# A change to a kernel

A Trainium2 kernel in raw Bass for eight cores. Each change is traced through the code before it is run; then its result is given, and at the end why.

## The inputs

From the reference program:

~~~python
kernel_name = 'mk_recurrent_d1_jaxref_r8_1c3831'
~~~

The reference program's inputs, by name, type and shape, before any split over the cores:

~~~text
L0_attn_x: float32 [32, 256, 128]
L0_attn_rel_pos: float32 [16, 256]
L0_attn_in_proj_w: float32 [384, 128]
L0_attn_in_proj_b: float32 [384]
L0_attn_out_w: float32 [128, 128]
L0_attn_out_b: float32 [128]
L0_attn_w1: float32 [512, 128]
L0_attn_b1: float32 [512]
L0_attn_w2: float32 [128, 512]
L0_attn_b2: float32 [128]
L0_attn_ln1_g: float32 [128]
L0_attn_ln1_b: float32 [128]
L0_attn_ln2_g: float32 [128]
L0_attn_ln2_b: float32 [128]
L0_ffn_W_r: float32 [128, 128]
L0_ffn_W_k: float32 [128, 128]
L0_ffn_W_v: float32 [128, 128]
L0_ffn_mu_r: float32 [128]
L0_ffn_mu_k: float32 [128]
~~~

## The kernel

This version passes the check below. Parts that the changes do not touch are left out, as marked.

~~~python
from contextlib import ExitStack
import numpy as np
import concourse.bass as bass
from concourse import mybir
CORES = 8
ALL_BATCHES, SEQ, EMB, HEADS = 32, 256, 128, 16
BATCHES = ALL_BATCHES // CORES
PAIRS = BATCHES // 2
LAST, LATE = BATCHES - 1, BATCHES - 2
HEAD_DIM = EMB // HEADS
TILE = 128
TT = SEQ // TILE
HIDDEN = 4 * EMB
FT = HIDDEN // TILE
EPS = 1e-5
BOTH_SCALE, BOTH_OFFSET = 1 + EPS, EPS * EPS
MASKED = -1e30
QSCALE = HEAD_DIM ** -0.5
HALF = HEADS // 2
GROUP = 4
ROWS = 32
GROUPS = HEADS // GROUP
ALL_GROUPS = BATCHES * GROUPS
WHOLE_GROUPS = LAST * GROUPS
SCORES = TILE + SEQ
UNITS = 3
PARTS = 6
PART_UNITS = 2
QUERY_ORDER = (1, 0)
SQUARE = 32
TURN_LAG = 1
VALUE_LAG = 2
THIRD_BY_VECTOR = (1, 4, 8, 11)
HELD = 4
WARM_PRODUCTS = 11
C_ID = 0
C_WQ = C_ID + EMB
C_WK_ATT = C_WQ + EMB
C_BQ = C_WK_ATT + EMB
C_BK = C_BQ + 1
# ... lines 41 to 44 left out
C_MR = C_L2 + 1
C_MK = C_MR + 1
C_BV = C_MK + 1
C_B1 = C_BV + 1
C_MASK = C_B1 + FT
C_MIX = C_MASK + GROUPS
C_WV_ATT = C_MIX
C_WR = C_WV_ATT + EMB
C_WK = C_WR + EMB
C_WV = C_WK + EMB
C_MLP = C_WV + EMB
C_WO = C_MLP
C_W1 = C_WO + EMB
C_W2 = C_W1 + HIDDEN
C_BO = C_W2 + HIDDEN
C_B2 = C_BO + EMB
C_ALL = C_B2 + EMB
F32 = mybir.dt.float32
BF16 = mybir.dt.bfloat16
ALU = mybir.AluOpType
ACT = mybir.ActivationFunctionType
def group_heads(grp):
    return [grp // 2 * HALF + 2 * j + grp % 2 for j in range(GROUP)]
def first_step(b):
    return (b + 1) * GROUPS - 1 + VALUE_LAG
def gated_block(nc, x, consts, rel_qk, out):
    with ExitStack() as ctx:
        def sb(name, shape, dt=F32):
            return ctx.enter_context(nc.sbuf_tensor(name, shape, dt))
        def sem(name):
            return ctx.enter_context(nc.semaphore(name))
# ... lines 76 to 87 left out
        negmean = sb("negmean", [128, BATCHES, TT])
        xn0 = sb("xn0", [128, BATCHES, TT, EMB])
        xh = sb("xh", [128, 2, TT, EMB])
        xn0T = sb("xn0T", [128, BATCHES, SEQ + 1])
        xn1T = sb("xn1T", [128, BATCHES, SEQ])
        vst = sb("vst", [128, BATCHES, TT, HEADS, 32])
# ... lines 94 to 125 left out
        bank = {name: ctx.enter_context(nc.psum_tensor(name, [128, 512], F32))
                for name in ("psS0", "psS1", "psS2", "psS3", "psB0", "psB1", "psP", "psQ")}
        s_x = [sem(f"s_xin{b}") for b in range(BATCHES)]
        s_cqk, s_cmix, s_cmlp = sem("s_cqk"), sem("s_cmix"), sem("s_cmlp")
        s_relA = [sem(f"s_relA{grp}") for grp in range(GROUPS)]
        s_bq, s_fill, s_vfill, s_idle = sem("s_bq"), sem("s_fill"), sem("s_vfill"), sem("s_idle")
        s_stats, s_mv, s_lna, s_rstd = sem("s_stats"), sem("s_mv"), sem("s_lna"), sem("s_rstd")
        s_negmean, s_xh = sem("s_negmean"), sem("s_xh")
        s_xn0 = [sem(f"s_xnorm{b}") for b in range(BATCHES)]
        s_xhps, s_xn0ps, s_xn1T, s_xn0T = sem("s_xhps"), sem("s_xn0ps"), sem("s_xn1T"), sem("s_xn0T")
        s_qps, s_kaps, s_q = sem("s_qps"), sem("s_kaps"), sem("s_q")
        s_kT, s_first, s_km = sem("s_kT"), sem("s_first"), sem("s_km")
# ... lines 138 to 163 left out
        def col(c):
            return cst[:, c:c + 1]
        def spread(c):
            return cst[:, c:c + EMB].unsqueeze(1).to_broadcast([128, TT, EMB])
        def thirds(g):
            by_vector = sum(done <= g for done in THIRD_BY_VECTOR)
            return (s_again2, by_vector) if g in THIRD_BY_VECTOR else (s_less2, g + 1 - by_vector)
        def chains(s):
            return [(b, s - first_step(b)) for b in range(LAST) if -2 <= s - first_step(b) <= 1]
        def part_tiles(m):
            if m < GROUPS:
                return [(m, 1, slice(0, SEQ))]
            first = 2 * (m - GROUPS)
            return [(first + w, 0, slice(w * TILE, (w + 1) * TILE)) for w in range(2)]
        def part_score(m):
            flat = score[:].rearrange("p a g s -> p (a g s)")
            size = GROUP * SEQ
            return flat[:, m % 3 * size:(m % 3 + 1) * size].rearrange("p (g s) -> p g s", g=GROUP)
        def part_prob(m, i):
            n = PART_UNITS * m + i
            return prob[:, n // UNITS, n % UNITS]
        def part_rel(grp, j, t):
            return relA[:, GROUP * grp + j, SEQ - (t + 1) * TILE:SEQ]
        def head_index(grp, j):
            return (WHOLE_GROUPS + grp) * GROUP + j
        XH_BANK = ["psB0", "psQ", "psP", "psP"]
        XN0_BANK = ["psP", "psQ", "psP", "psP"]
        QK_BANK = [None, "psQ", "psB1", "psB1"]
        V_BANK = ["psP", "psP"]
        MIX_K_BANK = ["psP", "psP"]
        MIX_R_BANK = ["psQ", "psB1"]
        MIX_Y_BANK = ["psQ", "psB1"]
        BIAS_BANK = "psQ"
        ATTEND_BANK = ["psP", "psQ", "psP"]
        MIDDLE_BANK = ["psP", "psP", "psP"]
        UP_BANK = [("psP", "psQ"), ("psP", "psQ"), ("psS1", "psS2")]
        DOWN_BANK = ["psP", "psP", "psP"]
        TILE_ATTEND_BANK = {1: "psS0", 0: "psS3"}
        TILE_MIDDLE_BANK = {1: "psS0", 0: "psQ"}
        TILE_UP_BANK = {1: ("psB0", "psB1"), 0: ("psS2", "psS0")}
        TILE_DOWN_BANK = {1: "psS1", 0: "psS3"}
        def q_source(b):
            return bank["psQ" if b == 0 else QK_BANK[b]][:, 0:SEQ]
        def k_source(b):
            return bank["psB1"][:, 0:SEQ] if b == 0 else bank[QK_BANK[b]][:, SEQ:2 * SEQ]
        block = ctx.enter_context(nc.Block())
        @block.sync
        def _(sp):
            xv = x.rearrange("b (t p) e -> b p t e", p=TILE)
            ov = out.rearrange("b (t p) e -> b p t e", p=TILE)
            def load_x(b):
                sp.dma_start(xin[:, b], xv[b]).then_inc(s_x[b], 16)
            def load_rel(grp):
                rows = slice(grp * GROUP, (grp + 1) * GROUP)
                sp.dma_start(relA[:, rows], rel_qk[:, rows]).then_inc(s_relA[grp], 16)
            def store_out(b):
                sp.wait_ge(s_yo[b], 1)
                sp.dma_start(ov[b], yo[:, b % 2]).then_inc(s_out[b], 16)
            def store_half(k, t):
                sp.wait_ge(s_halves, k + 1)
                sp.dma_start(ov[LAST, :, t], yo[:, LAST % 2, t]).then_inc(s_out[LAST], 16)
            load_x(0)
            sp.dma_start(cst[:, 0:C_MIX], consts[:, 0:C_MIX]).then_inc(s_cqk, 16)
            load_x(1)
            load_rel(0)
            load_x(2)
            load_x(3)
            sp.dma_start(cst[:, C_MIX:C_MLP], consts[:, C_MIX:C_MLP]).then_inc(s_cmix, 16)
            for grp in range(1, GROUPS):
                load_rel(grp)
            sp.dma_start(cst[:, C_MLP:C_ALL], consts[:, C_MLP:C_ALL]).then_inc(s_cmlp, 16)
            for b in range(LAST):
                store_out(b)
            for k, t in enumerate(QUERY_ORDER):
                store_half(k, t)
            for b in range(BATCHES):
                sp.wait_ge(s_out[b], 16 * TT if b == LAST else 16)
        @block.gpsimd
        def _(pool):
            def power(b0, b1, n):
                pool.wait_ge(s_lna, n)
                nc.gpsimd.tensor_tensor(rstd[:, :, b0:b1], lna[:, :, b0:b1], neghalf[:, :, b0:b1],
                                        ALU.pow).then_inc(s_rstd, 1)
            def norm0(b):
                pool.wait_ge(s_rstd, min(b + 2, 4))
                pool.wait_ge(s_negmean, min(b + 1, 3))
                for t in range(TT):
                    ins = nc.gpsimd.tensor_scalar(xn0[:, b, t], xin[:, b, t], negmean[:, b, t:t + 1],
                                                  rstd[:, 0, b, t:t + 1], ALU.add, ALU.mult)
                ins.then_inc(s_xn0[b], 1)
            def keys_apart(b):
                first = 0 if b else 1
                pool.wait_ge(s_kT, b + 1)
                shape = [128, GROUPS - first, SEQ]
                nc.gpsimd.tensor_tensor(kM[:, b, first:GROUPS], kT[:, b].unsqueeze(1).to_broadcast(shape),
                                        cst[:, C_MASK + first:C_MASK + GROUPS].unsqueeze(2).to_broadcast(shape),
                                        ALU.mult).then_inc(s_km, 1)
            def differences(p):
                pool.wait_ge(s_xn0T, 2 * p + 2)
                if p:
                    pool.wait_ge(s_xk, p)
                    pool.wait_ge(s_xr, p)
                both = slice(2 * p, 2 * p + 2)
                nc.gpsimd.tensor_tensor(dx[:], xn0T[:, both, 1:SEQ + 1], xn0T[:, both, 0:SEQ],
                                        ALU.subtract).then_inc(s_dx, 1)
            def square(p):
                pool.wait_ge(s_krelu, p + 1)
                nc.gpsimd.tensor_tensor(krelu[:], krelu[:], krelu[:], ALU.mult).then_inc(s_kact, 1)
            def less_max(g):
                pool.wait_ge(s_max, GROUP * g + 2)
                for t, keys in enumerate((slice(0, TILE), slice(TILE, SCORES))):
                    rows = score[:, g % 2, 0:2, keys]
                    top = negmax[:, GROUP * g:GROUP * g + 2, t].unsqueeze(2).to_broadcast(list(rows.shape))
                    ins = nc.gpsimd.tensor_tensor(rows, top, rows, ALU.subtract)
                ins.then_inc(s_less01, 1)
# ... lines 279 to 286 left out
            def tile_power(k, t):
                pool.wait_ge(s_tvar, k + 1)
                nc.gpsimd.tensor_tensor(lnb[:, 1, t:t + 1], lnb[:, 0, t:t + 1], neghalf[:, 0, 0, 0:1],
                                        ALU.pow).then_inc(s_tln, 1)
            def residual(b):
                pool.wait_ge(s_bo, 1)
                pool.wait_ge(s_xn0[b], 1)
                if b:
                    pool.wait_ge(s_x1, TT * b)
                bias = bo[:].unsqueeze(1).to_broadcast([128, TT, EMB])
                nc.gpsimd.tensor_tensor(xb[:], xn0[:, b], bias, ALU.add).then_inc(s_xb, 1)
            def power2(b):
                pool.wait_ge(s_var2, b + 1)
                nc.gpsimd.tensor_tensor(lnb[:, 1], lnb[:, 0], neghalf[:, 0, 0], ALU.pow).then_inc(s_ln2, 1)
            def norm2(b):
                nc.gpsimd.tensor_scalar(lnb[:, 2], mv2[:, :, 0], -1.0, 1.0, ALU.mult, ALU.mult).then_inc(s_mean2, 1)
                pool.wait_ge(s_ln2, b + 1)
                pool.wait_ge(s_mean2, b + 1)
                if b:
                    pool.wait_ge(s_x2Tps, b)
                for t in range(TT):
                    ins = nc.gpsimd.tensor_scalar(xh2[:, t], x1[:, b % 2, t], lnb[:, 2, t:t + 1],
                                                  lnb[:, 1, t:t + 1], ALU.add, ALU.mult)
                ins.then_inc(s_xh2, 1)
            def without_down(b):
                pool.wait_ge(s_cmlp, 16)
                if b < LAST:
                    pool.wait_ge(s_x1, TT * (b + 1))
                else:
                    pool.wait_ge(s_tx1, TT)
                nc.gpsimd.tensor_tensor(x1b[:], x1[:, b % 2], spread(C_B2), ALU.add).then_inc(s_x1b, 1)
# ... lines 318 to 323 left out
            def finish(b):
                pool.wait_ge(s_gy, b + 1)
                pool.wait_ge(s_base, b + 1)
                if b >= 2:
                    pool.wait_ge(s_out[b - 2], 16)
                nc.gpsimd.tensor_tensor(yo[:, b % 2], gy[:], base[:, b % 2], ALU.add).then_inc(s_yo[b], 1)
            nc.gpsimd.memset(neghalf[:], -0.5).then_inc(s_fill, 1)
            nc.gpsimd.memset(xn0T[:, :, 0:1], 0.0).then_inc(s_fill, 1)
            nc.gpsimd.memset(vst[:, 1:BATCHES], 0.0).then_inc(s_fill, 1)
            pool.wait_ge(s_fill, 3)
            pool.wait_ge(s_vfill, 1)
            for i in (1, 0):
                pool.wait_ge(s_lna, 1)
                nc.gpsimd.tensor_tensor(rstd[:, i, 0], lna[:, i, 0], neghalf[:, i, 0], ALU.pow).then_inc(s_rstd, 1)
            for gg in range(2):
                column = vst[:].rearrange("p s t (m g) w -> p (s t m) g w", g=2)[:, :, gg, 16 + 8 * gg:17 + 8 * gg]
                nc.gpsimd.memset(column, 1.0).then_inc(s_fill, 1)
            power(1, 2, 2)
            norm0(1)
            pool.wait_ge(s_cqk, 16)
            keys_apart(0)
            for s in range(WHOLE_GROUPS):
                if s in (6, 10):
                    keys_apart(s // GROUPS + 1)
                if s in (7, 11):
                    power2(s // GROUPS - 1)
                    norm2(s // GROUPS - 1)
                less_max(s)
                if s == 0:
                    power(2, BATCHES, 3)
                if s == 1:
                    norm0(2)
                    norm0(3)
                if s == 2:
                    differences(0)
                    keys_apart(1)
                if s == 5:
                    square(0)
                if s == 7:
                    differences(1)
                if s == 8:
                    without_down(0)
                if s == 11:
                    square(1)
                if s in (5, 9):
                    residual(s // GROUPS - 1)
            part_less_max(0)
            without_down(1)
            finish(0)
            part_less_max(1)
            residual(LATE)
            part_less_max(2)
            finish(1)
            part_less_max(3)
            power2(LATE)
            part_less_max(4)
            part_less_max(5)
            norm2(LATE)
            residual(LAST)
            without_down(LATE)
            for k, t in enumerate(QUERY_ORDER):
                tile_power(k, t)
            without_down(LAST)
            finish(LATE)
        @block.scalar
        def _(act):
            def turned(b):
                act.wait_ge(s_xhps, b + 1)
                if b:
                    act.wait_ge(s_xn0ps, b + 1)
                nc.scalar.activation(xn1T[:, b], bank[XH_BANK[b]][:, 0:SEQ], ACT.Identity, scale=col(C_G1),
                                     bias=col(C_L1)).then_inc(s_xn1T, 1)
            def turned0(b):
                act.wait_ge(s_fill, 2)
                act.wait_ge(s_xn0ps, b + 1)
                nc.scalar.activation(xn0T[:, b, 1:SEQ + 1], bank[XN0_BANK[b]][:, SEQ:2 * SEQ],
                                     ACT.Copy).then_inc(s_xn0T, 1)
            def queries(b):
                act.wait_ge(s_qps, b + 1)
                if b:
                    act.wait_ge(s_kaps, b + 1)
                nc.scalar.activation(qT[:, b], q_source(b), ACT.Identity, scale=QSCALE, bias=bqs[:]).then_inc(s_q, 1)
            def keys(b):
                nc.scalar.activation(kT[:, b], k_source(b), ACT.Identity, bias=col(C_BK)).then_inc(s_kT, 1)
            def values(p):
                act.wait_ge(s_vps, p + 1)
                dst = vst[:, 2 * p:2 * p + 2].rearrange("p s t h w -> p (s t h w)")
                dst = bass.AP(dst.tensor, dst.offset,
                              [list(dst.ap[0]), [64, 2 * TT * HEADS // 2], [32 + HEAD_DIM, 2], [1, HEAD_DIM]])
                nc.scalar.activation(dst, bank[V_BANK[p]][:].rearrange("p (m g w) -> p m g w", g=2, w=HEAD_DIM),
                                     ACT.Copy).then_inc(s_v, 1)
            def relu_k(p):
                act.wait_ge(s_kps, p + 1)
                if p:
                    act.wait_ge(s_yps, p)
                nc.scalar.activation(krelu[:], bank[MIX_K_BANK[p]][:], ACT.Relu, scale=0.5).then_inc(s_krelu, 1)
            def tanh_r(p):
                act.wait_ge(s_rps, p + 1)
                nc.scalar.activation(thr[:, p], bank[MIX_R_BANK[p]][:], ACT.Tanh, scale=0.5).then_inc(s_thr, 1)
            def tanh_y(p):
                act.wait_ge(s_y2, p + 1)
                if p:
                    act.wait_ge(s_gate, p)
                nc.scalar.activation(thy[:], thr[:, p], ACT.Tanh).then_inc(s_thy, 1)
            def less_max(g, j, done):
                n = GROUP * g + j
                act.wait_ge(s_max, n + 1)
                for t, keys in enumerate((slice(0, TILE), slice(TILE, SCORES))):
                    rows = score[:, g % 2, j, keys]
                    ins = nc.scalar.activation(rows, rows, ACT.Identity, scale=-1.0, bias=negmax[:, n, t:t + 1])
                ins.then_inc(done, 1)
            def exponentiate(g, i):
                act.wait_ge(s_turned, UNITS * g + i + 1)
                if g >= HELD:
                    act.wait_ge(s_pv, g // 2 - 1)
                nc.scalar.activation(prob[:, g % HELD, i], bank[f"psB{i % 2}"][:], ACT.Exp).then_inc(s_prob, 1)
            def take_middle(b):
                act.wait_ge(s_x2Tps, b + 1)
                if b:
                    act.wait_ge(s_upps, 2 * b)
                nc.scalar.activation(xmT[:], bank[MIDDLE_BANK[b]][:, 0:SEQ], ACT.Identity, scale=col(C_G2),
                                     bias=col(C_L2)).then_inc(s_xmT, 1)
# ... lines 446 to 454 left out
            def part_less_max(m, j):
                act.wait_ge(s_pmax, GROUP * m + j + 1)
                for grp, t, keys in part_tiles(m):
                    rows = part_score(m)[:, j, keys]
                    n = head_index(grp, j)
                    ins = nc.scalar.activation(rows, rows, ACT.Identity, scale=-1.0, bias=negmax[:, n, t:t + 1])
                ins.then_inc(s_pless23, 1)
            def part_exponentiate(m, i):
                act.wait_ge(s_pturned, PART_UNITS * m + i + 1)
                act.wait_ge(s_pv, (WHOLE_GROUPS - HELD + (PART_UNITS * m + i) // UNITS) // 2 + 1)
                nc.scalar.activation(part_prob(m, i), bank[f"psB{i}"][:], ACT.Exp).then_inc(s_pprob, 1)
            def tile_middle(k, t):
                act.wait_ge(s_upps, 2 * LAST)
                act.wait_ge(s_tmid, k + 1)
                nc.scalar.activation(xmT[:, t * TILE:(t + 1) * TILE], bank[TILE_MIDDLE_BANK[t]][:, 0:TILE], ACT.Identity,
                                     scale=col(C_G2), bias=col(C_L2)).then_inc(s_txmT, 1)
            def tile_hidden(k, t):
                act.wait_ge(s_dnps, LAST)
                act.wait_ge(s_tup, 2 * k + 1)
                for i in range(2):
                    ins = nc.scalar.activation(hT[:, i, t * TILE:(t + 1) * TILE],
                                               bank[TILE_UP_BANK[t][0]][:, i * TILE:(i + 1) * TILE], ACT.Relu,
                                               bias=col(C_B1 + i))
                ins.then_inc(s_th, 1)
            act.wait_ge(s_fill, 1)
            nc.scalar.activation(warm[:], neghalf[:, 0, 0, 0:1], ACT.Exp)
            act.wait_ge(s_cqk, 16)
            turned(0)
            act.wait_ge(s_bq, 1)
            queries(0)
            act.wait_ge(s_kaps, 1)
            act.wait_ge(s_first, 1)
            keys(0)
            for s in range(WHOLE_GROUPS):
                g = s - TURN_LAG
                if s == 0:
                    turned0(0)
                    turned(1)
                    turned0(1)
                if s == 4:
                    turned(3)
                    turned0(3)
                if s == 5:
                    tanh_r(0)
                if s == 6:
                    queries(2)
                    keys(2)
                if s == 8:
                    take_middle(0)
                if s == 9:
                    hidden(0, 1)
                if s == 10:
                    queries(3)
                    keys(3)
                if g >= 0:
                    exponentiate(g, 0)
                    if s == 10:
                        relu_k(1)
                    exponentiate(g, 1)
                if s == 1:
                    queries(1)
                    keys(1)
                if s == 8:
                    tanh_y(0)
                if s not in THIRD_BY_VECTOR:
                    less_max(s, 2, s_less2)
                if s == 1:
                    act.wait_ge(s_fill, 5)
                    values(0)
                if s == 4:
                    relu_k(0)
                if s == 8:
                    hidden(0, 0)
                if g >= 0 and s % 2 == 0:
                    exponentiate(g, 2)
                less_max(s, 3, s_less3)
                if s % 2 == 1:
                    exponentiate(g, 2)
                if s == 2:
                    turned(2)
                    turned0(2)
                if s == 5:
                    values(1)
            g = WHOLE_GROUPS - 1
            tanh_r(1)
            take_middle(1)
            exponentiate(g, 0)
            exponentiate(g, 1)
            part_less_max(0, 2)
            hidden(1, 0)
            exponentiate(g, 2)
            part_less_max(0, 3)
            hidden(1, 1)
            for m in range(1, PARTS - 1):
                part_exponentiate(m - 1, 0)
                part_exponentiate(m - 1, 1)
                part_less_max(m, 2)
                part_less_max(m, 3)
                if m == 1:
                    tanh_y(1)
# ... lines 555 to 568 left out
        def _(dve):
            def token_stats(b):
                dve.wait_ge(s_x[b], 16)
                for t in range(TT):
                    ins = nc.vector.bn_stats(stats[:, b, t], xin[:, b, t])
                ins.then_inc(s_stats, 1)
            def token_means(b):
                dve.wait_ge(s_stats, b + 1)
                for t in range(TT):
                    ins = nc.vector.bn_aggr(mv[:, b, t], stats[:, b, t])
                ins.then_inc(s_mv, 1)
            def norm_args(b0, b1):
                dve.wait_ge(s_mv, b1)
                v = mv[:, b0:b1, :, 1]
                nc.vector.tensor_scalar(lna[:, 1, b0:b1], v, BOTH_SCALE, BOTH_OFFSET, ALU.mult, ALU.add)
                nc.vector.tensor_scalar(lna[:, 0, b0:b1], v, EPS, None, ALU.add).then_inc(s_lna, 1)
                nc.vector.tensor_scalar(negmean[:, b0:b1], mv[:, b0:b1, :, 0], -1.0, None,
                                        ALU.mult).then_inc(s_negmean, 1)
            def norm1(b):
                if b >= 2:
                    dve.wait_ge(s_xhps, b - 1)
                for t in range(TT):
                    ins = nc.vector.tensor_scalar(xh[:, b % 2, t], xin[:, b, t], mv[:, b, t, 0:1],
                                                  rstd[:, 1, b, t:t + 1], ALU.subtract, ALU.mult)
                ins.then_inc(s_xh, 1)
            def first_keys(g0, g1):
                dve.wait_ge(s_kaps, 1)
                shape = [128, g1 - g0, SEQ]
                nc.vector.scalar_tensor_tensor(out=kM[:, 0, g0:g1], in0=k_source(0).unsqueeze(1).to_broadcast(shape),
                                               scalar=col(C_BK),
                                               in1=cst[:, C_MASK + g0:C_MASK + g1].unsqueeze(2).to_broadcast(shape),
                                               op0=ALU.add, op1=ALU.mult).then_inc(s_first, 1)
            def mix(p, dst, c, done, used):
                both = slice(2 * p, 2 * p + 2)
                dve.wait_ge(s_dx, p + 1)
                if p:
                    dve.wait_ge(used, p)
                nc.vector.scalar_tensor_tensor(out=dst[:], in0=dx[:], scalar=col(c), in1=xn0T[:, both, 0:SEQ],
                                               op0=ALU.mult, op1=ALU.add).then_inc(done, 1)
            def product(p):
                dve.wait_ge(s_yps, p + 1)
                dve.wait_ge(s_thr, p + 1)
                nc.vector.scalar_tensor_tensor(out=thr[:, p], in0=thr[:, p], scalar=1.0, in1=bank[MIX_Y_BANK[p]][:],
                                               op0=ALU.add, op1=ALU.mult).then_inc(s_y2, 1)
            def gates(p):
                dve.wait_ge(s_thy, p + 1)
                nc.vector.scalar_tensor_tensor(out=gate[:, 2 * p:2 * p + 2].rearrange("p b n -> p (b n)"), in0=thy[:],
                                               scalar=1.0, in1=thr[:, p], op0=ALU.add, op1=ALU.mult).then_inc(s_gate, 1)
            def row_max(n):
# ... lines 618 to 622 left out
                dve.wait_ge(s_sps, n + 1)
                for t, keys in enumerate((slice(0, TILE), slice(TILE, SCORES))):
                    ins = nc.vector.tensor_tensor_reduce(
                        out=score[:, g % 2, j, keys], in0=bank[f"psS{j}"][:, keys],
# ... lines 627 to 629 left out
            def less_max(g, j, done):
                n = GROUP * g + j
                dve.wait_ge(s_max, n + 1)
                for t, keys in enumerate((slice(0, TILE), slice(TILE, SCORES))):
                    ins = nc.vector.scalar_tensor_tensor(
                        out=score[:, g % 2, j, keys], in0=bank[f"psS{j}"][:, keys], scalar=negmax[:, n, t:t + 1],
                        in1=relA[:, n % HEADS, SEQ - (t + 1) * TILE:SEQ], op0=ALU.add, op1=ALU.add)
                ins.then_inc(done, 1)
            def turn_heads(b, u):
                dve.wait_ge(s_pv, 2 * b + u + 1)
                nc.vector.transpose(heads[:, u].rearrange("p n i g w -> p (n i g w)"),
                                    bank["psQ"][:, 0:SEQ]).then_inc(s_heads, 1)
            def normalise(b, u):
                dve.wait_ge(s_heads, 2 * b + u + 1)
                nc.vector.reciprocal(rsum[:, u], heads[:, u, :, 1, :, 0]).then_inc(s_rsum, 1)
                dve.wait_ge(s_rsum, 2 * b + u + 1)
                nc.vector.tensor_tensor(
                    on[:, :, u], heads[:, u, :, 0],
                    rsum[:, u].unsqueeze(3).to_broadcast([128, SEQ // SQUARE, 2, HEAD_DIM]), ALU.mult).then_inc(s_on, 1)
            def turn_back(b):
                dve.wait_ge(s_on, 2 * b + 2)
                if b:
                    dve.wait_ge(s_attps, b)
                nc.vector.transpose(onT[:], on[:].rearrange("p n u g w -> p (n u g w)")).then_inc(s_onT, 1)
            def add_biases():
                dve.wait_ge(s_bvps, 1)
                nc.vector.tensor_tensor(bo[:], bank[BIAS_BANK][:, 0:EMB], cst[:, C_BO:C_BO + EMB],
                                        ALU.add).then_inc(s_bo, 1)
            def middle_stats(b):
                dve.wait_ge(s_attps, b + 1)
                dve.wait_ge(s_xb, b + 1)
                if b >= 2:
                    dve.wait_ge(s_x1b, b - 1)
                for t in range(TT):
                    nc.vector.tensor_tensor(x1[:, b % 2, t], bank[ATTEND_BANK[b]][:, t * EMB:(t + 1) * EMB],
                                            xb[:, t], ALU.add).then_inc(s_x1, 1)
                for t in range(TT):
                    dve.wait_ge(s_x1, TT * b + t + 1)
                    nc.vector.bn_stats(stats2[:, t], x1[:, b % 2, t]).then_inc(s_st2, 1)
                if b:
                    dve.wait_ge(s_xh2, b)
                for t in range(TT):
                    dve.wait_ge(s_st2, TT * b + t + 1)
                    ins = nc.vector.bn_aggr(mv2[:, t], stats2[:, t])
                ins.then_inc(s_mv2, 1)
                dve.wait_ge(s_mv2, b + 1)
                nc.vector.tensor_scalar(lnb[:, 0], mv2[:, :, 1], EPS, None, ALU.add).then_inc(s_var2, 1)
# ... lines 677 to 698 left out
            def tile_heads(k, t):
                blocks = slice(t * TILE // SQUARE, (t + 1) * TILE // SQUARE)
                dve.wait_ge(s_tpv, 2 * k + 2)
                nc.vector.transpose(heads[:, k].rearrange("p n i g w -> p (n i g w)"),
                                    bank["psQ"][:, 0:SEQ]).then_inc(s_theads, 1)
                dve.wait_ge(s_theads, k + 1)
                nc.vector.reciprocal(rsum[:, k], heads[:, k, :, 1, :, 0]).then_inc(s_trsum, 1)
# ... lines 706 to 726 left out
            def tile_norm(k, t):
                dve.wait_ge(s_tln, k + 1)
                dve.wait_ge(s_x2Tps, LAST)
                nc.vector.tensor_scalar(xh2[:, t], x1[:, LAST % 2, t], mv2[:, t, 0:1], lnb[:, 1, t:t + 1],
                                        ALU.subtract, ALU.mult).then_inc(s_txh, 1)
# ... lines 732 to 748 left out
            def gate_down(b):
                dve.wait_ge(s_dnps, b + 1)
                dve.wait_ge(s_gate, b // 2 + 1)
                if b:
                    dve.wait_ge(s_yo[b - 1], 1)
                ps = bank[DOWN_BANK[b]]
                nc.vector.tensor_tensor(gy[:], ps[:, 0:SEQ].rearrange("p (t e) -> p t e", t=TT),
                                        gate[:, b].rearrange("p (t e) -> p t e", t=TT), ALU.mult).then_inc(s_gy, 1)
# ... lines 757 to 761 left out
            dve.wait_ge(s_rstd, 1)
            norm1(0)
            dve.wait_ge(s_cqk, 16)
            nc.vector.tensor_scalar(bqs[:], col(C_BQ), QSCALE, None, ALU.mult).then_inc(s_bq, 1)
# ... lines 766 to 769 left out
            for t in range(TT):
                ins = nc.vector.tensor_scalar(xn0[:, 0, t], xin[:, 0, t], mv[:, 0, t, 0:1], rstd[:, 0, 0, t:t + 1],
                                              ALU.subtract, ALU.mult)
            ins.then_inc(s_xn0[0], 1)
            first_keys(0, 1)
            dve.wait_ge(s_rstd, 3)
            norm1(1)
            for s in range(WHOLE_GROUPS):
                for j in range(GROUP):
                    row_max(s * GROUP + j)
                if s in THIRD_BY_VECTOR:
                    less_max(s, 2, s_again2)
                for b, at in chains(s):
                    if at == -2:
                        turn_heads(b, 0)
                        normalise(b, 0)
                    if at == 0:
                        turn_heads(b, 1)
                        normalise(b, 1)
                        turn_back(b)
                    if at == 1:
                        middle_stats(b)
                if s == 10:
                    gate_down(0)
                if s == 0:
                    for b in range(2, BATCHES):
                        token_stats(b)
                    for b in range(2, BATCHES):
                        token_means(b)
                    norm_args(2, BATCHES)
                if s == 1:
                    dve.wait_ge(s_rstd, 4)
                    norm1(2)
                if s == 2:
                    add_biases()
                    norm1(3)
                if s == 3:
                    mix(0, xkT, C_MK, s_xk, s_kps)
                    mix(0, xrT, C_MR, s_xr, s_rps)
                if s == 6:
                    product(0)
                if s == 8:
                    gates(0)
                    mix(1, xkT, C_MK, s_xk, s_kps)
                if s == 9:
                    mix(1, xrT, C_MR, s_xr, s_rps)
            for m in range(PARTS):
                for j in range(GROUP):
                    part_row_max(m, j)
                if m == 0:
                    product(1)
                if m == 1:
                    turn_heads(LATE, 1)
                    normalise(LATE, 1)
                    turn_back(LATE)
                    gate_down(1)
                if m == 2:
                    gates(1)
                if m == 3:
                    middle_stats(LATE)
            part_less_max(PARTS - 1, 3)
# ... lines 831 to 836 left out
            gate_down(LATE)
            for k, t in enumerate(QUERY_ORDER):
                tile_hidden(k, t)
            for k, t in enumerate(QUERY_ORDER):
                tile_out(k, t)
        @block.tensor
        def _(pe):
            released = {}
            def claim(name, *by):
                for done, value in released.get(name, ()):
                    pe.wait_ge(done, value)
                released[name] = by
                return bank[name]
            def turn(dst, src):
                return nc.tensor.transpose(dst, src, ident)
            def weights(c, n=EMB):
                return cst[:, c:c + n]
            def keep_warm(n):
                for _ in range(n):
                    nc.tensor.matmul(bank["psS3"][:], idle[:, 0:128], idle[:], start=True, stop=True)
            def turn_normed(b):
                if b:
                    ps = claim(XH_BANK[b], (s_xn1T, b + 1), (s_xn0T, b + 1))
                else:
                    ps = claim(XH_BANK[b], (s_xn1T, b + 1))
                pe.wait_ge(s_xh, b + 1)
                for t in range(TT):
                    ins = turn(ps[:, t * TILE:(t + 1) * TILE], xh[:, b % 2, t])
                ins.then_inc(s_xhps, 1)
            def turn_normed0(b):
                ps = bank[XN0_BANK[b]] if b else claim(XN0_BANK[b], (s_xn0T, 1))
                pe.wait_ge(s_xn0[b], 1)
                for t in range(TT):
                    ins = turn(ps[:, SEQ + t * TILE:SEQ + (t + 1) * TILE], xn0[:, b, t])
                ins.then_inc(s_xn0ps, 1)
            def project_qk(b):
                if b == 0:
                    claim("psQ", (s_q, 1))
                    claim("psB1", (s_first, 1), (s_kT, 1))
                else:
                    claim(QK_BANK[b], (s_q, b + 1), (s_kT, b + 1))
                pe.wait_ge(s_xn1T, b + 1)
                nc.tensor.matmul(k_source(b), weights(C_WK_ATT), xn1T[:, b], start=True, stop=True).then_inc(s_kaps, 1)
                nc.tensor.matmul(q_source(b), weights(C_WQ), xn1T[:, b], start=True, stop=True).then_inc(s_qps, 1)
            def project_v(p):
                ps = claim(V_BANK[p], (s_v, p + 1))
                pe.wait_ge(s_cmix, 16)
                pe.wait_ge(s_xn1T, 2 * p + 2)
                for n in range(2 * TT):
                    b, t = 2 * p + n // TT, n % TT
                    ins = nc.tensor.matmul(ps[:, n * EMB:(n + 1) * EMB], xn1T[:, b, t * TILE:(t + 1) * TILE],
                                           weights(C_WV_ATT), start=True, stop=True)
                ins.then_inc(s_vps, 1)
            def mix_k(p):
                ps = claim(MIX_K_BANK[p], (s_krelu, p + 1))
                pe.wait_ge(s_xk, p + 1)
                nc.tensor.matmul(ps[:], weights(C_WK), xkT[:], start=True, stop=True).then_inc(s_kps, 1)
            def mix_r(p):
                ps = claim(MIX_R_BANK[p], (s_thr, p + 1))
                pe.wait_ge(s_xr, p + 1)
                for n in range(2 * TT):
                    ins = nc.tensor.matmul(ps[:, n * EMB:(n + 1) * EMB],
                                           xrT[:, n // TT, n % TT * TILE:(n % TT + 1) * TILE], weights(C_WR),
                                           start=True, stop=True)
                ins.then_inc(s_rps, 1)
            def mix_y(p):
                ps = claim(MIX_Y_BANK[p], (s_y2, p + 1))
                pe.wait_ge(s_kact, p + 1)
                for n in range(2 * TT):
                    ins = nc.tensor.matmul(ps[:, n * EMB:(n + 1) * EMB], krelu[:, n * TILE:(n + 1) * TILE],
                                           weights(C_WV), start=True, stop=True)
                ins.then_inc(s_yps, 1)
            def scores(g):
# ... lines 910 to 918 left out
                for j in range(GROUP):
                    rows = slice(ROWS * j, ROWS * (j + 1))
                    if j == 2 and g in THIRD_BY_VECTOR:
                        ps = claim("psS2", thirds(g))
                    else:
                        ps = claim(f"psS{j}", (s_max, GROUP * g + j + 1))
                    nc.tensor.matmul(ps[:, 0:TILE], qT[rows, b, 0:TILE], kM[rows, b, grp, 0:TILE], start=True, stop=True)
                for j in range(GROUP):
                    rows = slice(ROWS * j, ROWS * (j + 1))
                    nc.tensor.matmul(bank[f"psS{j}"][:, TILE:SCORES], qT[rows, b, TILE:SEQ], kM[rows, b, grp, :],
                                     start=True, stop=True).then_inc(s_sps, 1)
            def turn_scores(g, i):
                ps = claim(f"psB{i % 2}", (s_prob, UNITS * g + i + 1))
                if i == 0:
                    pe.wait_ge(s_less01, g + 1)
                if i == 1:
                    for done, value in (thirds(g), (s_less3, g + 1)):
                        pe.wait_ge(done, value)
                for n in range(GROUP):
                    if i == 2:
                        rows = score[:, g % 2, n, SEQ:SCORES]
                    else:
                        rows = score[:, g % 2, 2 * i + n // 2, n % 2 * TILE:(n % 2 + 1) * TILE]
                    ins = turn(ps[:, n * TILE:(n + 1) * TILE], rows)
                ins.then_inc(s_turned, 1)
            def weigh_values(p):
                b, u = p // 2, p % 2
                ps = claim("psQ", (s_heads, p + 1))
                if u == 0:
                    pe.wait_ge(s_v, b // 2 + 1)
                for gg in range(2):
                    g = 2 * p + gg
                    pe.wait_ge(s_prob, UNITS * (g + 1))
                    for kt in range(TT):
                        for j in range(GROUP):
                            w = vst[:, b, kt, group_heads(g % GROUPS)[j], :]
                            if kt == 0:
                                o = ps[ROWS * j:ROWS * (j + 1), 0:SEQ]
                                pr = prob[:, g % HELD, j // 2, (j % 2) * SEQ:(j % 2 + 1) * SEQ]
                            else:
                                o = ps[ROWS * j:ROWS * (j + 1), TILE:SEQ]
                                pr = prob[:, g % HELD, 2, j * TILE:(j + 1) * TILE]
                            ins = nc.tensor.matmul(o, w, pr, start=(gg == 0 and kt == 0),
                                                   stop=(gg == 1 and kt == 1), skip_group_check=True)
                ins.then_inc(s_pv, 1)
            def weigh_bias():
                ps = claim(BIAS_BANK, (s_bo, 1))
                pe.wait_ge(s_cmlp, 16)
                nc.tensor.matmul(ps[:, 0:EMB], col(C_BV).to_broadcast([128, TILE]), weights(C_WO), start=True,
                                 stop=True).then_inc(s_bvps, 1)
            def attend(b):
                ps = claim(ATTEND_BANK[b], (s_x1, TT * (b + 1)))
                pe.wait_ge(s_onT, b + 1)
                pe.wait_ge(s_cmlp, 16)
# ... lines 973 to 976 left out
            def turn_middle(b):
                ps = claim(MIDDLE_BANK[b], (s_xmT, b + 1))
                pe.wait_ge(s_xh2, b + 1)
                for t in range(TT):
                    ins = turn(ps[:, t * TILE:(t + 1) * TILE], xh2[:, t])
                ins.then_inc(s_x2Tps, 1)
            def up(b, i):
                ps = claim(UP_BANK[b][i], (s_h, 2 * b + i + 1))
                pe.wait_ge(s_xmT, b + 1)
                for j in range(2):
                    ins = nc.tensor.matmul(ps[:, j * SEQ:(j + 1) * SEQ], weights(C_W1 + (2 * i + j) * TILE), xmT[:],
                                           start=True, stop=True)
                ins.then_inc(s_upps, 1)
            def down_half(b, t):
                ps = claim(DOWN_BANK[b], (s_gy, b + 1)) if t == 0 else bank[DOWN_BANK[b]]
                for k in range(FT):
                    if k % 2 == 0:
# ... lines 994 to 998 left out
            def part_scores(m):
# ... lines 1000 to 1002 left out
                for grp, t, cols in part_tiles(m):
                    for j in range(GROUP):
                        rows = slice(ROWS * j, ROWS * (j + 1))
                        if cols.start == 0 and m == PARTS - 1 and j == 3:
                            ps = claim("psS3", (s_pagain3, 1))
                        elif cols.start == 0:
                            ps = claim(f"psS{j}", (s_pmax, GROUP * m + j + 1))
                        else:
                            ps = bank[f"psS{j}"]
                        ins = nc.tensor.matmul(ps[:, cols], qT[rows, LAST, t * TILE:(t + 1) * TILE],
# ... lines 1013 to 1015 left out
            def turn_part(m, i):
                ps = claim(f"psB{i}", (s_pprob, PART_UNITS * m + i + 1))
                if i == 0:
                    pe.wait_ge(s_pless01, m + 1)
                elif m < PARTS - 1:
                    pe.wait_ge(s_pless23, 2 * m + 2)
                else:
                    pe.wait_ge(s_pless23, 2 * m + 1)
                    pe.wait_ge(s_pagain3, 1)
                for n in range(GROUP):
                    ins = turn(ps[:, n * TILE:(n + 1) * TILE],
                               part_score(m)[:, 2 * i + n // 2, n % 2 * TILE:(n % 2 + 1) * TILE])
                ins.then_inc(s_pturned, 1)
            def weigh_tile(k, t, u):
                ps = claim("psQ", (s_theads, k + 1)) if u == 0 else bank["psQ"]
                pe.wait_ge(s_v, PAIRS)
                for gg in range(2):
                    m, first = (2 * u + gg, 0) if t else (GROUPS + u, gg * TILE)
                    pe.wait_ge(s_pprob, PART_UNITS * (m + 1))
                    for kt in range(t + 1):
# ... lines 1036 to 1043 left out
            def tile_attend(k, t):
                ps = claim(TILE_ATTEND_BANK[t], (s_tx1, k + 1))
                pe.wait_ge(s_tonT, k + 1)
                nc.tensor.matmul(ps[:, 0:EMB], onT[:, t * TILE:(t + 1) * TILE], weights(C_WO), start=True,
                                 stop=True).then_inc(s_tatt, 1)
            def tile_turn(k, t):
                ps = claim(TILE_MIDDLE_BANK[t], (s_txmT, k + 1))
                pe.wait_ge(s_txh, k + 1)
                turn(ps[:, 0:TILE], xh2[:, t]).then_inc(s_tmid, 1)
            def tile_up(k, t):
                for i in range(2):
                    ps = claim(TILE_UP_BANK[t][i], (s_hv if i else s_th, k + 1))
                    pe.wait_ge(s_txmT, k + 1)
                    for j in range(2):
# ... lines 1058 to 1060 left out
            def tile_down(k, t):
                ps = claim(TILE_DOWN_BANK[t], (s_tgy, k + 1))
                for i in range(FT):
                    if i == 0:
                        pe.wait_ge(s_th, k + 1)
                    if i == 2:
                        pe.wait_ge(s_hv, k + 1)
                    ins = nc.tensor.matmul(ps[:, 0:EMB], hT[:, i, t * TILE:(t + 1) * TILE], weights(C_W2 + i * EMB),
                                           start=(i == 0), stop=(i == FT - 1))
                ins.then_inc(s_tdown, 1)
            pe.wait_ge(s_idle, 1)
            keep_warm(WARM_PRODUCTS)
            pe.wait_ge(s_cqk, 16)
            turn_normed(0)
            project_qk(0)
            for s in range(WHOLE_GROUPS):
                scores(s)
                if s >= TURN_LAG:
                    turn_scores(s - TURN_LAG, 0)
                    turn_scores(s - TURN_LAG, 1)
                if s % 2 == 1 and s >= 3:
                    weigh_values((s - 3) // 2)
                    turn_scores(s - TURN_LAG, 2)
                if s == 0:
                    turn_normed0(0)
                    turn_normed(1)
                    turn_normed0(1)
                    project_qk(1)
                if s == 1:
                    project_v(0)
                if s in (2, 3):
                    turn_normed(s)
                    turn_normed0(s)
                if s == 4:
                    mix_k(0)
                if s == 5:
                    project_v(1)
                if s in (6, 10):
                    attend(s // GROUPS - 1)
                if s in (7, 11):
                    turn_middle(s // GROUPS - 1)
                if s == 8:
                    up(0, 0)
                if s == 9:
                    mix_k(1)
                if s == 1 or s % 2 == 0 and s:
                    turn_scores(s - TURN_LAG, 2)
                if s == 2:
                    weigh_bias()
                if s == 4:
                    mix_r(0)
                if s == 5:
                    project_qk(2)
                if s == 6:
                    mix_y(0)
                if s == 8:
                    up(0, 1)
                if s == 9:
                    project_qk(3)
                if s == 10:
                    down_half(0, 0)
                    down_half(0, 1)
                if s == 11:
                    mix_r(1)
            g = WHOLE_GROUPS - 1
            part_scores(0)
            turn_scores(g, 0)
            turn_scores(g, 1)
            up(1, 0)
            turn_scores(g, 2)
            up(1, 1)
            mix_y(1)
            for m in range(1, PARTS):
# ... lines 1134 to 1163 left out
def kernel(**inputs):
# ... lines 1165 to 1167 left out
    def t(w):
        return np.ascontiguousarray(w.T)
    def row(v):
        return np.tile(v[None, :], (128, 1))
    def column(v):
        return v[:, None]
    by_tile = np.array([group_heads(grp) for grp in range(GROUPS)])
    order = (by_tile.T[:, :, None] * HEAD_DIM + np.arange(HEAD_DIM)).reshape(-1)
    mask = (np.arange(EMB)[:, None] // HEAD_DIM % GROUPS == np.arange(GROUPS)[None, :]).astype(np.float32)
    w_q, w_k, w_v = a["L0_attn_in_proj_w"].reshape(3, EMB, EMB)
    b_q, b_k, b_v = a["L0_attn_in_proj_b"].reshape(3, EMB)
    turned = np.arange(EMB).reshape(2, GROUP, 2, HEAD_DIM).transpose(1, 0, 2, 3).reshape(-1)
    w2 = t(a["L0_attn_w2"]).reshape(FT, TILE, EMB).transpose(1, 0, 2).reshape(TILE, HIDDEN)
    consts = np.ascontiguousarray(np.concatenate([
        np.eye(128, dtype=np.float32), t(w_q[order]), t(w_k[order]), column(b_q[order]), column(b_k[order]),
        column(a["L0_attn_ln1_g"]), column(a["L0_attn_ln1_b"]), column(a["L0_attn_ln2_g"]),
        column(a["L0_attn_ln2_b"]), column(a["L0_ffn_mu_r"]), column(a["L0_ffn_mu_k"]), column(b_v[turned]),
        t(a["L0_attn_b1"].reshape(FT, TILE)), mask,
        t(w_v), t(a["L0_ffn_W_r"]), t(a["L0_ffn_W_k"]), t(a["L0_ffn_W_v"]),
        t(a["L0_attn_out_w"])[turned], t(a["L0_attn_w1"]), w2, row(a["L0_attn_out_b"]), row(a["L0_attn_b2"])], axis=1))
    rel = np.concatenate([np.full((HEADS, TILE), MASKED, np.float32), a["L0_attn_rel_pos"][:, :SEQ]], axis=1)
    i, j = np.arange(TILE)[:, None], np.arange(SEQ)[None, :]
# ... lines 1190 to 1193 left out
    args = [nc.dram_tensor("in_x", (BATCHES, SEQ, EMB), F32, kind="ExternalInput").ap()]
    args += [nc.dram_tensor(name, v.shape, F32, kind="ExternalInput").ap() for name, v in shared.items()]
    args.append(nc.dram_tensor("out_0", (BATCHES, SEQ, EMB), F32, kind="ExternalOutput").ap())
    gated_block(nc, *args)
    r = _run(nc, [{"in_x": x[c * BATCHES:(c + 1) * BATCHES], **shared} for c in range(CORES)],
             core_ids=list(range(CORES)))
    return np.concatenate([r.results[c]["out_0"] for c in range(CORES)], axis=0)
~~~

## The check

Each version is built for the chip and then run in the instruction-level simulator with its race detector on. The run must end, and the outputs must be finite and agree with the reference within bounds. A version can fail by a data race, a semaphore race, a deadlock, NaN or inf, wrong values, a read of memory that it has not written, or a refusal by the build. The simulator fills memory that was never written with NaN and refuses most reads of bytes that still belong to an earlier tile. The race detector takes semaphore waits and drains, with what follows from them, as order. Queue order serves between TensorE's matmuls and transposes, except in the row-tile case below; on another engine it does not order a compute instruction's write after an earlier compute instruction's read, whatever the distance. It also counts as data races, when nothing orders them, two engines on one PSUM bank and 32-partition quadrant, reads included; two matmuls from different row tiles of one tiling mode into one bank and quadrant; and two Pool instructions in which different Q7 cores both read or both write the same 16 partitions, the cores being counted from each operand's start partition. A wait on an engine's compute instruction covers its earlier compute instructions. Most reads of SBUF or PSUM bytes last written under another tensor's name are refused, padding included.

## Change 1, to the kernel above

~~~diff
--- before.py
+++ after.py
@@ -187,7 +187,7 @@
         def head_index(grp, j):
             return (WHOLE_GROUPS + grp) * GROUP + j
         XH_BANK = ["psB0", "psQ", "psP", "psP"]
-        XN0_BANK = ["psP", "psQ", "psP", "psP"]
+        XN0_BANK = ["psP", "psP", "psP", "psP"]
         QK_BANK = [None, "psQ", "psB1", "psB1"]
         V_BANK = ["psP", "psP"]
         MIX_K_BANK = ["psP", "psP"]
@@ -202,6 +202,8 @@
         TILE_MIDDLE_BANK = {1: "psS0", 0: "psQ"}
         TILE_UP_BANK = {1: ("psB0", "psB1"), 0: ("psS2", "psS0")}
         TILE_DOWN_BANK = {1: "psS1", 0: "psS3"}
+        def xn0_cols(b):
+            return slice(SEQ, 2 * SEQ) if b else slice(0, SEQ)
         def q_source(b):
             return bank["psQ" if b == 0 else QK_BANK[b]][:, 0:SEQ]
         def k_source(b):
@@ -350,12 +352,13 @@
                     norm2(s // GROUPS - 1)
                 less_max(s)
                 if s == 0:
+                    differences(0)
+                if s == 1:
                     power(2, BATCHES, 3)
-                if s == 1:
+                if s == 2:
                     norm0(2)
                     norm0(3)
-                if s == 2:
-                    differences(0)
+                if s == 3:
                     keys_apart(1)
                 if s == 5:
                     square(0)
@@ -389,7 +392,7 @@
         def _(act):
             def turned(b):
                 act.wait_ge(s_xhps, b + 1)
-                if b:
+                if b >= 2:
                     act.wait_ge(s_xn0ps, b + 1)
                 nc.scalar.activation(xn1T[:, b], bank[XH_BANK[b]][:, 0:SEQ], ACT.Identity, scale=col(C_G1),
                                      bias=col(C_L1)).then_inc(s_xn1T, 1)
@@ -398,6 +401,11 @@
                 act.wait_ge(s_xn0ps, b + 1)
                 nc.scalar.activation(xn0T[:, b, 1:SEQ + 1], bank[XN0_BANK[b]][:, SEQ:2 * SEQ],
                                      ACT.Copy).then_inc(s_xn0T, 1)
+            def turned0_first():
+                act.wait_ge(s_fill, 2)
+                act.wait_ge(s_xn0ps, 2)
+                nc.scalar.activation(xn0T[:, 0:2, 1:SEQ + 1], bank["psP"][:].rearrange("p (b n) -> p b n", b=2),
+                                     ACT.Copy).then_inc(s_xn0T, 2)
             def queries(b):
                 act.wait_ge(s_qps, b + 1)
                 if b:
@@ -488,13 +496,11 @@
             for s in range(WHOLE_GROUPS):
                 g = s - TURN_LAG
                 if s == 0:
-                    turned0(0)
                     turned(1)
-                    turned0(1)
-                if s == 4:
+                    turned0_first()
+                if s == 5:
                     turned(3)
                     turned0(3)
-                if s == 5:
                     tanh_r(0)
                 if s == 6:
                     queries(2)
@@ -530,7 +536,7 @@
                 less_max(s, 3, s_less3)
                 if s % 2 == 1:
                     exponentiate(g, 2)
-                if s == 2:
+                if s == 3:
                     turned(2)
                     turned0(2)
                 if s == 5:
@@ -791,21 +797,20 @@
                         middle_stats(b)
                 if s == 10:
                     gate_down(0)
-                if s == 0:
+                if s == 1:
                     for b in range(2, BATCHES):
                         token_stats(b)
                     for b in range(2, BATCHES):
                         token_means(b)
                     norm_args(2, BATCHES)
-                if s == 1:
+                if s == 2:
                     dve.wait_ge(s_rstd, 4)
                     norm1(2)
-                if s == 2:
-                    add_biases()
-                    norm1(3)
                 if s == 3:
                     mix(0, xkT, C_MK, s_xk, s_kps)
+                    norm1(3)
                     mix(0, xrT, C_MR, s_xr, s_rps)
+                    add_biases()
                 if s == 6:
                     product(0)
                 if s == 8:
@@ -855,7 +860,7 @@
                 for _ in range(n):
                     nc.tensor.matmul(bank["psS3"][:], idle[:, 0:128], idle[:], start=True, stop=True)
             def turn_normed(b):
-                if b:
+                if b >= 2:
                     ps = claim(XH_BANK[b], (s_xn1T, b + 1), (s_xn0T, b + 1))
                 else:
                     ps = claim(XH_BANK[b], (s_xn1T, b + 1))
@@ -864,10 +869,10 @@
                     ins = turn(ps[:, t * TILE:(t + 1) * TILE], xh[:, b % 2, t])
                 ins.then_inc(s_xhps, 1)
             def turn_normed0(b):
-                ps = bank[XN0_BANK[b]] if b else claim(XN0_BANK[b], (s_xn0T, 1))
+                ps = bank[XN0_BANK[b]] if b else claim(XN0_BANK[b], (s_xn0T, 2))
                 pe.wait_ge(s_xn0[b], 1)
                 for t in range(TT):
-                    ins = turn(ps[:, SEQ + t * TILE:SEQ + (t + 1) * TILE], xn0[:, b, t])
+                    ins = turn(ps[:, xn0_cols(b)][:, t * TILE:(t + 1) * TILE], xn0[:, b, t])
                 ins.then_inc(s_xn0ps, 1)
             def project_qk(b):
                 if b == 0:
@@ -1082,15 +1087,12 @@
                     weigh_values((s - 3) // 2)
                     turn_scores(s - TURN_LAG, 2)
                 if s == 0:
+                    turn_normed(1)
                     turn_normed0(0)
-                    turn_normed(1)
                     turn_normed0(1)
                     project_qk(1)
                 if s == 1:
                     project_v(0)
-                if s in (2, 3):
-                    turn_normed(s)
-                    turn_normed0(s)
                 if s == 4:
                     mix_k(0)
                 if s == 5:
@@ -1105,10 +1107,13 @@
                     mix_k(1)
                 if s == 1 or s % 2 == 0 and s:
                     turn_scores(s - TURN_LAG, 2)
-                if s == 2:
+                if s == 3:
                     weigh_bias()
                 if s == 4:
                     mix_r(0)
+                if s in (3, 4):
+                    turn_normed(s - 1)
+                    turn_normed0(s - 1)
                 if s == 5:
                     project_qk(2)
                 if s == 6:
~~~

### Trace

1. Hunks, in order.
 - `XN0_BANK[1]` moves from psQ to psP.
 - New `xn0_cols(b)`: columns 0:256 for b=0, otherwise 256:512.
 - Pool: `differences(0)` goes to s=0, `power(2, BATCHES, 3)` to s=1, `norm0(2)` and `norm0(3)` to s=2, `keys_apart(1)` to s=3.
 - Scalar: `turned(1)` loses its `s_xn0ps` wait. New `turned0_first` reads all of psP, writes `xn0T[:, 0:2]` and adds 2 to `s_xn0T`. `turned(3)`/`turned0(3)` go to s=5, `turned(2)`/`turned0(2)` to the end of s=3.
 - Vector: statistics go to s=1, `norm1(2)` to s=2, `norm1(3)` and `add_biases` into s=3.
 - Tensor: `turn_normed(1)` releases psQ on `s_xn1T` alone. `turn_normed0(0)` claims psP with `(s_xn0T, 2)`. At s=0 `turn_normed(1)` comes first. `weigh_bias` goes to s=3, the turns of 2 and 3 to the ends of s=3 and s=4.

2. psP at s=0. `turn_normed0(0)` is psP's first claim, since `turn_normed(0)` uses psB0. It writes 0:256; `turn_normed0(1)` uses `bank["psP"]` and writes 256:512. Does the scalar read overlap the second write? `act.wait_ge(s_xn0ps, 2)` needs both increments. The read `rearrange("p (b n) -> p b n", b=2)` gives [128, 2, 256], matching `xn0T[:, 0:2, 1:SEQ + 1]`. b=0 comes from columns 0:256, as `xn0_cols` wrote it. The next claim, `project_v(0)`, waits for `s_xn0T` 2. Closed.

3. psQ at s=0. `project_qk(0)` left `(s_q, 1)`, which `turn_normed(1)` waits for. It writes 0:256; `turned(1)` waits `s_xhps` 2 and reads it. No xn0 data lies in psQ now, so dropping the `s_xn0ps` wait removes no needed order. `project_qk(1)` writes both halves after `s_xn1T` 2.

4. The increment of 2. Values of `s_xn0T` become 2, 3, 4 instead of 1 to 4. Its waiters: `differences(p)` at 2 and 4, psP claims at 2, 3, 4. No waiter asks for 1. The Trainium skill's overview says DMA semaphores step by 16 and compute semaphores by 1. Could the build refuse the 2? Every other printed compute increment is 1, so nothing printed proves 2 is taken; the skill page does not describe a refusal. This stays as a residual doubt, while the counting itself is consistent.

5. Pool at s=0. `differences(0)` waits for `s_xn0T` 2, behind `turned0_first`, behind both xn0 turns. `xn0[0]` comes from vector before its loop, `xn0[1]` from `norm0(1)`, ahead of the Pool loop. `turn_normed(1)` needs `s_xh` 2, also pre-loop. No part of this chain needs a later Pool instruction. Column 0 of `xn0T` was filled by Pool, with `pool.wait_ge(s_fill, 3)` behind it. `dx` is written for the first time. No cycle.

6. Statistics. Vector s=1: row maxima, `less_max(1, 2, s_again2)`, statistics of 2 and 3, `norm_args(2, 4)` giving `s_lna` 3 and `s_negmean` 3. Pool s=1: `less_max(1)` waits for `s_max` 6, already behind the vector's maxima; then power at `s_lna` 3 gives `s_rstd` 4 (two start powers, `power(1, 2, 2)`, this one). Vector s=2 waits `s_rstd` 4 after its maxima of group 2. Those need `scores(2)`, not the Pool's power. `norm1(2)` waits `s_xhps` 1 before reusing `xh` slot 0; `norm1(3)` waits 2 for slot 1. Pool `norm0(2)` waits `s_rstd` 4 and `s_negmean` 3. The producers all precede.

7. `keys_apart(1)` at Pool s=3 waits `s_kT` 2, made by scalar `keys(1)` at s=1. The order of `s_km` increments is unchanged. The first consumer is `scores(4)`; its leading waits are left out. Pool `less_max(3)` needs only group 3, so no cycle arises.

8. `weigh_bias` now follows `weigh_values(0)` at s=3, both on psQ. It waits `s_heads` 1. `chains(3)` has b=0 at 3-5=-2, so vector runs `turn_heads(0, 0)` on `s_pv` 1 before its s=3 block. Is there a loop with `add_biases`, which waits `s_bvps` 1? Tensor needs only `s_heads` 1 and `s_cmlp`, both earlier than `add_biases`. `weigh_values(0)` needs `s_prob` 6 (group 1, scalar s=2) and `s_v` 1 (scalar s=1). The vector read of psQ is complete at `s_heads` 1, so the bank is not shared. `start=True` on the bias product clears old bits in that bank, whose earlier group is finished and read.

9. Tensor s=3 tail: `turn_normed(2)` claims psP on `(s_v, 1)` and needs `s_xh` 3; `turn_normed0(2)` needs `xn0[2]`, Pool s=2. Scalar s=3 has finished `exponentiate(2, 2)` and both group-3 subtractions before waiting in `turned(2)`. So `turn_scores(2, 2)`, ahead of the turns, is not starved. `turned(2)` wants 3 and 3; `turned0(2)` reads psP 256:512, giving `s_xn0T` 3.

10. Tensor s=4: `scores(4)`, `turn_scores(3, 0)` and `(3, 1)`, then `mix_k(0)` claims psP on `s_xn1T` 3 and `s_xn0T` 3, and waits `s_xk` 1 from vector s=3, whose `s_dx` 1 came at Pool s=0. Vector's reads in `mix` follow `s_dx`, hence `s_xn0T` 2. `mix_r(0)` claims psQ on `(s_bo, 1)`, which `add_biases` gives at vector s=3 without needing s=4. Then `turn_normed(3)` claims psP on `(s_krelu, 1)`: scalar s=4 runs `relu_k(0)` after `exponentiate(3, 1)`. Its `exponentiate(3, 2)` follows `turn_scores(3, 2)`, ahead of these turns. No wait points backwards.

11. Scalar s=5: `turned(3)` and `turned0(3)` wait for 4 and 4 from tensor s=4, then `tanh_r(0)` reads psQ. Tensor s=5 reaches `weigh_values(1)`, claiming psQ on `s_thr` 1. Before it, `turn_scores(4, 0)` needs `s_prob` 12 and `turn_scores(4, 1)` needs `s_again2` and `s_less3` 5, all from step 4. `project_v(1)` then claims psP on 4 and 4. `project_qk(2)` uses psB1, untouched by the change.

12. Later readers. `residual(0)` on Pool at s=5 waits `s_bo` 1. `differences(1)` at s=7 waits `s_xn0T` 4, `s_xk` 1, `s_xr` 1. Removed waits were replaced in steps 2 and 3. The vector's constants for `add_biases` are ordered through `s_bvps`, after tensor's `s_cmlp` wait. The left-out lines of `scores` and `row_max` are not altered by the diff.

13. Weighing. The riskiest new access is the joint scalar read of psP, closed by `act.wait_ge(s_xn0ps, 2)` and the release `(s_xn0T, 2)`. The moved `weigh_bias` is closed by the psQ claim on `(s_heads, 1)`. No race or cycle turned up. What remains is the compute increment of 2, which might be refused. The forecast is a pass.

Verdict before the run: it passes the check (chance of passing: 85 in 100).

### Result

The version passed the check. It also gave the right result on a Trainium2 chip.

## Why change 1 passed

A near version failed with a data race:

~~~text
PsumBankConflict: PSUM bank conflict (core 0): Activation READ(psP) and the earlier PE WRITE(psP) both use PSUM bank 6, partitions 0-31, and nothing orders them: the earlier instruction is PE instruction #29 and engine Activation is only synchronized with PE instructions through #27.
Prior Instruction I-1155 :  PE Matmult out=[dt.float32@psP_set+128:[[512, 128], [1, 128]]] in=[dt.float32@cst_set:[[2321, 128], [1, 128]], dt.float32@xn0_set+384:[[1024, 128], [1, 128]]] start_tensor_calc=True stop_tensor_calc=True is_transpose=True tile_size=(128, 128) tile_position=(0, 0)  update:S[s_xn0ps]++1
[cut]
~~~

From that version to this one:

~~~diff
--- before.py
+++ after.py
@@ -204,5 +204,5 @@
         TILE_DOWN_BANK = {1: "psS1", 0: "psS3"}
         def xn0_cols(b):
-            return slice(0, SEQ) if b == 1 else slice(SEQ, 2 * SEQ)
+            return slice(SEQ, 2 * SEQ) if b else slice(0, SEQ)
         def q_source(b):
             return bank["psQ" if b == 0 else QK_BANK[b]][:, 0:SEQ]
@@ -400,6 +400,11 @@
                 act.wait_ge(s_fill, 2)
                 act.wait_ge(s_xn0ps, b + 1)
-                nc.scalar.activation(xn0T[:, b, 1:SEQ + 1], bank[XN0_BANK[b]][:, xn0_cols(b)],
+                nc.scalar.activation(xn0T[:, b, 1:SEQ + 1], bank[XN0_BANK[b]][:, SEQ:2 * SEQ],
                                      ACT.Copy).then_inc(s_xn0T, 1)
+            def turned0_first():
+                act.wait_ge(s_fill, 2)
+                act.wait_ge(s_xn0ps, 2)
+                nc.scalar.activation(xn0T[:, 0:2, 1:SEQ + 1], bank["psP"][:].rearrange("p (b n) -> p b n", b=2),
+                                     ACT.Copy).then_inc(s_xn0T, 2)
             def queries(b):
                 act.wait_ge(s_qps, b + 1)
@@ -493,6 +498,5 @@
                 if s == 0:
                     turned(1)
-                    turned0(0)
-                    turned0(1)
+                    turned0_first()
                 if s == 5:
                     turned(3)
~~~

The change puts both first transposes, of `xn0[0]` and `xn0[1]`, into psP, which is bank 6 in the message. The tensor engine issues them one after the other under one claim, because b=1 takes `bank[XN0_BANK[b]]` without waiting for a release; between them it waits only for `s_xn0[1]`. The easy break is a scalar read of the first half while the second half is still being written. Different columns do not help: the check counts two engines on one bank and 32-partition quadrant as a race, and the PSUM page says disjoint columns of one bank collide on the chip.

The near version read the halves separately. Its `turned0(0)` waited `act.wait_ge(s_xn0ps, b + 1)`, that is 1, which does not cover b=1's transposes. The message shows this: the PE write reads `xn0_set+384`, which is `xn0[:, 1, 1]`, and lands at `psP_set+128`, since b=1 then used columns 0:256. It is PE instruction #29, while the scalar engine was synchronized only through #27. Counting the printed products and transposes in order (11 + 2 + 2 + 8 + 2 + 2) makes #27 the last transpose of b=0.

Here `turned0_first` waits `act.wait_ge(s_xn0ps, 2)` and reads the whole bank in one instruction. The next claim of psP waits `(s_xn0T, 2)`, so no later write overlaps that read.

The trace in hindsight. The forecast was right. Step 2 decided it: it asked whether the scalar read overlaps the second write, and closed that with the wait for 2 and the claim's release at 2.

In step 1, the statistics, norms and turns are placed as the diff places them; the counts in step 4 (2, 3, 4) and the `s_prob` value of 6 in step 8 recount correctly.

Step 4's doubt, whether a compute increment of 2 would be refused, is settled: this version builds, passes and runs correctly on the chip. Step 7 and step 12 lean on left-out lines of `scores` and `row_max`, and step 7 says so for the leading waits. Step 2 did not state the rule that the near version broke, bank and quadrant rather than bytes.

To carry over. When a change places two producers' results in different columns of one PSUM bank, check that the reader on another engine waits for the last write into that bank and quadrant, not only for the columns it reads, or that the later write waits for that read.
